# A change to a kernel

A Trainium2 kernel in raw Bass. Each change is traced through the code before it is run; then its result is given, and at the end why.

## The inputs

From the reference program:

~~~python
kernel_name = 'mk_early_fusion_d2_tok_img1024_r4_3d11f0'
~~~

The reference program's inputs, by name, type and shape:

~~~text
x: float32 [16, 3, 128, 128]
txt: float32 [16, 77, 256]
L0_tok_Wp: float32 [256, 768]
L0_tok_b: float32 [256]
L0_attn_Wq: float32 [256, 512]
L0_attn_Wkv: float32 [256, 1024]
L0_attn_Wo: float32 [512, 256]
L0_ffn_w_gate: float32 [256, 8]
L0_ffn_w_gate_up: float32 [8, 256, 2048]
L0_ffn_w_down: float32 [8, 1024, 256]
L1_attn_wq: float32 [256, 256]
L1_attn_wk: float32 [256, 256]
L1_attn_wv: float32 [256, 256]
L1_attn_wo_w: float32 [256, 256]
L1_attn_wo_b: float32 [256]
L1_ffn_attn_mask: bool [1024, 1024]
L1_ffn_Wg: float32 [256, 16]
L1_ffn_Wq: float32 [16, 256, 64]
L1_ffn_bq: float32 [16, 64]
L1_ffn_Wkv: float32 [16, 256, 128]
L1_ffn_bkv: float32 [16, 128]
L1_ffn_Wo: float32 [16, 64, 256]
L1_ffn_bo: float32 [256]
L1_ffn_ln_g: float32 [256]
L1_ffn_ln_b: float32 [256]
~~~

## The kernel

This version passes the check below. Parts that the changes do not touch are left out, as marked.

~~~python
import concourse.bass as bass
from concourse import mybir
from contextlib import ExitStack
IMAGES = 16
PATCHES = 64
TEXT = 77
SEQ = PATCHES + TEXT
D = 256
P = 128
KC = D // P
TILES = -(-IMAGES * SEQ // P)
ROWS = TILES * P
REST = SEQ - P
# ... lines 14 to 16 left out
H1, DH1 = 16, 16
V1 = DH1 + 1
HG = P // DH1
RQ = HG * REST
CH0 = INNER // P
KR = 32
# ... lines 23 to 35 left out
GT = TILES // GROUPS
HT = GT // 2
EXPW = KC * 2 * F + FK * D
# ... lines 39 to 60 left out
def fusion_kernel(nc, patches, txt, pos_table, row_vectors, w_tok, w_qkv0, w_o0, w_gate, w_gu, w_down,
                  w_qkv1, w_o1, rope, w_router, w_qkvf, b_qkvf, w_of, constants, out):
# ... lines 63 to 65 left out
    with ctx:
# ... lines 67 to 71 left out
        def over(name, buffer, at, width):
            return nc.alloc_sbuf_tensor_at(name, [P, width], f32, offset=starts[buffer] + 4 * at)[:, :]
# ... lines 74 to 79 left out
        v1_d = dram("v1_scratch", [ROWS, H1 * V1])
# ... lines 81 to 84 left out
        psum = ctx.enter_context(nc.psum_tensor("psum", [P, 8, 512], f32))
        const = sb("const", [P, C_WIDTH])
        ident = const[:, C_IDENT:C_IDENT + P]
        tri = const[:, C_TRI:C_TRI + P]
        blockones = const[:, C_BLOCK:C_BLOCK + P]
        headmask = const[:, C_HEAD:C_HEAD + 8]
# ... lines 91 to 108 left out
        wexp = sb("wexp", [P, 2 * EXPW])
# ... lines 110 to 118 left out
        work = sb("work", [P, 10024])
# ... lines 120 to 122 left out
        def S(name):
            if name not in sems:
                sems[name] = ctx.enter_context(nc.semaphore(name))
            return sems[name]
        def view(base, at, *shape):
            n = 1
            for x in shape:
                n *= x
            v = base[:, at:at + n]
            if len(shape) == 1:
                return v
            names = "abcd"[:len(shape)]
            return v.rearrange(f"p ({' '.join(names)}) -> p {' '.join(names)}", **dict(zip(names, shape)))
# ... lines 136 to 146 left out
        w0high = view(over("w0_high", "wexp", 0, KC * 3 * INNER), 0, KC, 3 * INNER)
        w0low = view(over("w0_low", "wexp", KC * 3 * INNER, KC * 3 * INNER), 0, KC, 3 * INNER)
# ... lines 149 to 200 left out
        wraw0 = view(wexp, 0, EXPW)
        whigh = over("w_high", "wexp", 0, 2 * EXPW)
# ... lines 203 to 205 left out
        yst = view(work, 8704, 2, D)
        yg = view(big, 0, 2, TILES, D)
        h0_img = h0_d[0:IMAGES * SEQ, :].rearrange("(b n) d -> b n d", n=SEQ)
        qkT1 = view(big, 2 * TILES * D, 4, ROWS)
        vst1 = view(work, 0, 2, H1, V1)
        rp = view(work, 544, 2, 3, P)
# ... lines 212 to 218 stand in the diff
        wr = view(wexp, 6016, 2, SEQ)
        wrT = view(wexp, 6298, 2, 2, RQ)
        avr = view(wexp, 6714, 2, HG, DH1)
        mr = view(wexp, 6970, 2)
        rr = view(wexp, 6972, 2)
        a1r = view(wexp, 6974, 2, 2, DH1)
        wts = view(big, 0, 2, 2, HG * SEQ)
        UNIT = 4 * SEQ
        FIRST_AT, LAST_AT = (0, UNIT + 4 * REST), (4 * P, UNIT)
        wT = view(big, 4512, 2, H1, P)
# ... lines 229 to 234 stand in the diff
        a1T_in = view(wexp, 7200, TILES, D)
        x3 = view(big, TILES * D, TILES, D)
        stg = view(work, 0, GT, 6)
        mvg = view(work, 40, GT, 2)
        rg = view(work, 56, GT)
        lg3 = view(work, 512, TILES, HF)
# ... lines 241 to 249 left out
        wf = view(wexp, 0, 2, KC, 3, 2 * DHF)
        wof = view(wexp, 1536, 2, D)
        bf = view(wexp, 2048, PAIRS, 3)
        hgp = view(wexp, 2072, 2, KC, 2, SEQ)
        qf = view(wexp, 3200, SEQ)
        kf = view(wexp, 3341, SEQ)
        vf = view(wexp, 10500, 2, SEQ)
        ef = view(wexp, 3623, SEQ)
        af = view(wexp, 3764, 2, SEQ)
        mf = view(wexp, 4046, 2)
        rf = view(wexp, 4048, 2)
        aofm = view(wexp, 4052, 2, 2, D)
        aofr = view(wexp, 5076, 2, 2, D)
# ... lines 263 to 270 left out
        def image_columns(x, c, lo, hi, b):
            return x.rearrange("p c (n i) -> p c n i", i=IMAGES)[:, c, lo:hi, ds(b, 1)].rearrange("p n o -> p (n o)")
        def image_rows(rows_d, lo, hi, b):
            return rows_d.rearrange("(n i) c -> n i c", i=IMAGES)[lo:hi, ds(b, 1), :]
# ... lines 275 to 281 left out
        DID = {name: n + 1 for n, name in enumerate((
# ... lines 283 to 287 left out
            "v1_ones",
# ... lines 289 to 297 left out
        def _(sp):
# ... lines 299 to 313 left out
            sp.dma_start(wrout_sb[:, :, :], w_router).then_inc(S("weights_ld"), 16)
# ... lines 315 to 323 left out
            sp.dma_start(wqkv1_sb, w_qkv1).then_inc(S("weights_ld"), 16)
            sp.dma_start(wo1_sb, w_o1).then_inc(S("weights_ld"), 16)
            sp.wait_ge(S("qkT_ready"), 2 * TILES + 2)
            for b in range(IMAGES):
# ... lines 328 to 331 left out
                sp.dma_start(vrest[:, s, :], v0_d[b * SEQ + P:b * SEQ + P + KR, :].unsqueeze(0).to_broadcast([CH0, KR, INNER])).then_inc(S(f"v0_ld{s}"), 16)
            sp.wait_ge(S("dve_did"), DID["tables_ready"])
# ... lines 334 to 339 left out
            for j in range(SLOT_TILES):
# ... lines 341 to 344 left out
                if j == 4:
                    sp.wait_ge(S("dve_did"), DID["moe_tok_ready"])
                    sp.dma_start(tok_d.rearrange("(t p) c -> p t c", p=P), tok[:, :, :]).then_inc(S("h2_st"), 16)
                if 4 <= j < 4 + GROUPS:
                    rows = slice((j - 4) * GT, (j - 3) * GT)
# ... lines 350 to 356 left out
            with sp.Fori(0, TILES // 2) as i:
                for s in range(2):
                    t = 2 * i + s
                    sp.wait_ge(S("qkr_ready"), t + 1)
                    sp.dma_start(rp[:, s, :, :], rope[:, ds(t, 1), :, :].rearrange("p o k n -> p (o k) n")).then_inc(S(f"rp_ld{s}"), 16)
# ... lines 362 to 364 left out
            with sp.Fori(0, IMAGES // 2) as i:
                for s in range(2):
                    b = 2 * i + s
                    sp.wait_ge(S("pv1_ps"), b + 1)
                    sp.dma_start(v1m[:, s, :, :], image_rows(v1_d, 0, P, b).rearrange("n o (h v) -> n (o h) v", h=H1)).then_inc(S(f"v1_ld{s}"), 16)
                    sp.dma_start(vraw[0:RQ, s, :], image_rows(v1_d, P, SEQ, b).rearrange("n o c -> o n c").to_broadcast([HG, REST, H1 * V1])).then_inc(S(f"v1_ld{s}"), 16)
# ... lines 371 to 374 left out
            for n, (lo, hi) in enumerate(A1_CHUNKS):
                sp.dma_start(a1T_in[:, lo:hi, :], ao1_d[lo * P:hi * P, :].rearrange("(t p) d -> p t d", p=P)).then_inc(S(f"aT_ld{n}"), 16)
# ... lines 377 to 407 left out
        def _(pool):
# ... lines 409 to 416 left out
            for n, (at, w_) in enumerate(((0, w_gu[0, :, 0:2048]), (2048, w_gu[0, :, 2048:4096]), (4096, w_down[0, :, :]))):
                pool.wait_ge(S("v0_ps"), 2 * n + 1)
                nc.gpsimd.dma_start(wraw0[:, at:at + 2048], w_).then_inc(S("wexp_ld"), 16)
# ... lines 420 to 426 left out
            pool.wait_ge(S("dve_did"), DID["tables_ready"])
            for e in range(1, EXPERTS):
                at = ((e + 1) % 2) * EXPW
# ... lines 430 to 434 left out
                nc.gpsimd.tensor_copy(f32r(whigh[:, at:at + EXPW]), wraw).then_inc(S("split"), 1)
                pool.wait_ge(S("split"), e + 3)
                nc.gpsimd.tensor_tensor(f32r(wlow[:, at:at + EXPW]), wraw, whigh[:, at:at + EXPW], ALU.subtract).then_inc(S("wexp_ready"), 1)
# ... lines 438 to 440 left out
            pool.wait_ge(S("h2_ld"), 32 * TILES)
            for s in range(2):
                pool.wait_ge(S(f"ys_st{s}"), 16 * ((SLOT_TILES + 1 - s) // 2 + 1))
            for t in range(TILES):
                if t >= RING:
# ... lines 446 to 451 stand in the diff
                for s in range(2):
                    b = 2 * i + s
# ... lines 454 to 465 stand in the diff
                    nc.gpsimd.tensor_tensor(vdiag[:, s, :, :, :], vraw[:, s, :].rearrange("p (g h v) -> p g h v", g=2, h=HG),
                                            restmask.unsqueeze(1).unsqueeze(3).to_broadcast([P, 2, HG, V1]), ALU.mult).then_inc(S("vdiag_ready"), 1)
            pool.wait_ge(S("xn1_ready"), TILES)
            nc.gpsimd.tensor_tensor(h[:, :, :], h[:, :, :], rowv[:, 1, :].unsqueeze(1).to_broadcast([P, TILES, D]), ALU.add).then_inc(S("pool_did"), 1)
            for g in range(GROUPS):
                pool.wait_ge(S("x3_ready"), (g + 1) * GT)
                nc.gpsimd.tensor_tensor(h[:, g * GT:(g + 1) * GT, :], h[:, g * GT:(g + 1) * GT, :], rowv[:, 4, :].unsqueeze(1).to_broadcast([P, GT, D]), ALU.add).then_inc(S("h3_ready"), 1)
# ... lines 473 to 483 left out
        def _(act):
# ... lines 485 to 505 left out
            nc.scalar.activation(f32r(w0high), wqkv_sb, ACT.Copy).then_inc(S("act_did"), 1)
# ... lines 507 to 510 left out
            def keep_qkT(t):
                for a in range(2):
                    act.wait_ge(S("qkT_ps"), 2 * t + a + 5)
                    nc.scalar.activation(qkT[:, 4 * a:4 * a + 4, ds(t * P, P)],
                                         psum[:, 6 + a, :].rearrange("p (k n) -> p k n", k=4), ACT.Copy).then_inc(S("qkT_ready"), 1)
            def keep_xT(t, s):
                act.wait_ge(S("xT_ps"), t + 1)
                nc.scalar.activation(f32r(xTh[:, s, :, :]), psum[:, 5, 0:D].rearrange("p (k n) -> p k n", k=KC), ACT.Copy).then_inc(S("xT_ready"), 1)
            def qkv_step(t, s, i, first=False, last=False):
# ... lines 520 to 523 left out
                nc.scalar.activation(vst[:, s, :], psum[:, 4, :], ACT.Copy).then_inc(S("v0_ready"), 1)
                if not first:
                    act.wait_ge(S("ssum_ready"), t)
                nc.scalar.activation(sq.rearrange("p (a n) -> p a n", a=2), psum[:, 2 * s:2 * s + 2, :], ACT.Square).then_inc(S("sq_ready"), 1)
                if not first:
# ... lines 529 to 532 left out
            qkv_step(0, 0, 0, first=True)
# ... lines 534 to 555 left out
            def keep_vs0(b):
# ... lines 557 to 559 left out
                nc.scalar.activation(vs[:, b % 2, :, :, :].rearrange("p c x n -> p c (x n)"), psum[:, 4:8, 0:2 * SEQ], ACT.Copy).then_inc(S("vs0_kept"), 1)
# ... lines 561 to 571 left out
            def keep_x2T(t, bank):
# ... lines 573 to 575 left out
                nc.scalar.activation(xT[:, :, :, :], psum[:, bank, :].rearrange("p (t k n) -> p t k n", t=2, k=KC), ACT.Copy).then_inc(S("rowsT_ready"), 2)
            def split_first(n):
                act.wait_ge(S("wexp_ld"), 16 * 3)
                w = slice(2048 * n, 2048 * n + 2048)
                nc.scalar.activation(f32r(whigh[:, EXPW:][:, w]), wraw0[:, w], ACT.Copy).then_inc(S("split"), 1)
# ... lines 581 to 598 left out
            act.wait_ge(S("dve_did"), DID["gmix_ready"])
# ... lines 600 to 606 left out
            def keep_xsT(j, s):
                act.wait_ge(S("xsT_ps"), j + 3)
                nc.scalar.activation(f32r(xTh[:, s, :, :]), psum[:, 6, 0:D].rearrange("p (k n) -> p k n", k=KC), ACT.Copy).then_inc(S("xsT_ready"), 1)
# ... lines 610 to 613 left out
            def keep_y(j, s, i):
                act.wait_ge(S("dn_ps"), 2 * j + 4)
                act.wait_ge(S(f"ys_st{s}"), 16 * (i + 1))
                nc.scalar.activation(yst[:, s, :], psum[:, 7, 0:D], ACT.Copy).then_inc(S("y_ready"), 1)
# ... lines 618 to 643 left out
            def keep_qkT1(t):
                act.wait_ge(S("qkT1_ps"), t + 3)
                nc.scalar.activation(qkT1[:, :, ds(t * P, P)], psum[:, 6, :].rearrange("p (k n) -> p k n", k=4), ACT.Copy).then_inc(S("qkT1_ready"), 1)
            def keep_x1T(t, s):
                act.wait_ge(S("rowsT_ps"), ROWS_X1 + t + 3)
                nc.scalar.activation(xT[:, s, :, :], psum[:, 5, 0:D].rearrange("p (k n) -> p k n", k=KC), ACT.Copy).then_inc(S("rowsT_ready"), 1)
            def qkv1_step(t):
# ... lines 651 to 655 left out
                act.wait_ge(S("dve_did"), DID["v1_ones"])
                nc.scalar.activation(vst1[:, s, :, 0:DH1], psum[:, 2 * s + 1, 0:D].rearrange("p (h v) -> p h v", h=H1), ACT.Copy).then_inc(S("v1_ready"), 1)
# ... lines 658 to 673 left out
            for s in range(2):
                act.sem_inc(S(f"a1_st{s}"), 16)
                act.sem_inc(S(f"a1r_st{s}"), 32)
            act.sem_inc(S("wT_ready"), 2)
            act.dma_start(ao1_d[IMAGES * SEQ:ROWS, :], zeros[0:ROWS - IMAGES * SEQ, :]).then_inc(S("zero_st"), 16)
            def exp1(b, s, u):
# ... lines 680 to 692 stand in the diff
                    m = nc.scalar.activation(wr[0:RQ, g, :], psum[0:RQ, 7, g * SEQ:(g + 1) * SEQ], ACT.Exp, bias=mr[0:RQ, g:g + 1],
                                             scale=DH1 ** -0.5, accum_out=rr[0:RQ, g:g + 1])
                m.then_inc(S("wr_ready"), 1)
            def keep_wrT(b):
                act.wait_ge(S("wrT_ps"), b + 1)
                for n, rows in enumerate((P, REST)):
                    m = nc.scalar.activation(wrT[0:rows, n, :, :], psum[0:rows, 7, n * 2 * RQ:(n + 1) * 2 * RQ].rearrange("p (g i) -> p g i", g=2), ACT.Copy)
                m.then_inc(S("wrT_ready"), 1)
            def store_main(b, s):
                act.wait_ge(S("a1_ready"), b + 1)
                act.dma_start(image_rows(ao1_d, 0, P, b).rearrange("n o d -> n (o d)"), a1m[:, s, :, :].rearrange("p h v -> p (h v)")).then_inc(S(f"a1_st{s}"), 16)
            def store_rest(b, s):
                act.wait_ge(S("a1r_ready"), b + 2)
                for g in range(2):
# ... lines 707 to 733 stand in the diff
                s = t % 2
                act.wait_ge(S("rowsT_ps"), ROWS_A1 + t + 3)
                if t >= 2:
                    act.wait_ge(S("product_ps"), PRODUCT_O1 + t + 1)
                nc.scalar.activation(xT[:, s, :, :], psum[:, s, 0:D].rearrange("p (k n) -> p k n", k=KC), ACT.Copy).then_inc(S("rowsT_ready"), 1)
            def root4(p_):
# ... lines 740 to 744 left out
            def keep_x3T(t):
# ... lines 746 to 749 left out
                nc.scalar.activation(x3T[:, s, :, :], psum[:, 5 + s, 0:D].rearrange("p (k n) -> p k n", k=KC), ACT.Copy).then_inc(S("xT_ready"), 1)
# ... lines 751 to 760 left out
            act.wait_ge(S("dve_did"), DID["lg3_ready"])
            nc.scalar.activation(lg3, lg3, ACT.Exp).then_inc(S("act_did"), 1)
            act.sem_inc(S("hgT_ready"), 4)
            with act.Fori(0, TILES // 2) as i:
                for s in range(2):
                    t = 2 * i + s
                    act.wait_ge(S("hg_ps"), t + 5)
                    for k in range(KC):
                        nc.scalar.activation(hgT[:, k, :, ds(t * GB, GB)].rearrange("p h b -> p b h"),
                                             psum[:, s, k * P:(k + 1) * P].rearrange("p (b h) -> p b h", b=GB), ACT.Copy).then_inc(S("hgT_ready"), 1)
# ... lines 771 to 773 left out
            def store_pair(p_):
# ... lines 775 to 777 left out
                act.dma_start(aof_bh[P:SEQ, 2 * p_:2 * p_ + 2, :], aofr[0:REST, s, :, :]).then_inc(S(f"aof_st{s}"), 16)
# ... lines 779 to 786 left out
            def root5(p_):
                act.wait_ge(S("ln_stats"), ROOT_5 + p_ + 1)
                at = 2 * p_ % GT
                nc.scalar.activation(rg[:, at:at + 2], mvg[:, at:at + 2, 1], ACT.Sqrt, bias=eps[:, :]).then_inc(S("ln_root"), 1)
# ... lines 791 to 802 left out
        def _(dve):
            c = Count()
            def step(ins):
                ins.then_inc(S("dve_step"), 1)
                dve.wait_ge(S("dve_step"), c.next())
            def root_tiles(lo, hi, n):
                for t in range(lo, hi):
                    m = nc.vector.bn_aggr(mv[:, t, :], st6[:, t, :])
                step(m)
                step(nc.vector.tensor_scalar(mv[:, lo:hi, 1], mv[:, lo:hi, 1], 1e-5, None, ALU.add))
                dve.sem_inc(S("ln_stats"), 1)
                dve.wait_ge(S("ln_root"), n)
                step(nc.vector.reciprocal(rstd[:, lo:hi], rstd[:, lo:hi]))
# ... lines 816 to 830 left out
            dve.sem_inc(S("dve_did"), 1)
# ... lines 832 to 846 left out
            def qk_step(t, s, ahead=2):
# ... lines 848 to 858 left out
                nc.vector.tensor_tensor(qkn[:, s, :].rearrange("p (g d) -> p g d", d=DH0),
                                        psum[:, 2 * s:2 * s + 2, :].rearrange("p a (g d) -> p (a g) d", d=DH0),
                                        snorm[:, s, :].unsqueeze(2).to_broadcast([P, 16, DH0]), ALU.mult).then_inc(S("qkn_ready"), 1)
# ... lines 862 to 993 left out
            step(nc.vector.tensor_tensor(cmp, total.unsqueeze(2).to_broadcast([P, EXPERTS, TILES]),
                                         q128.unsqueeze(1).to_broadcast([P, EXPERTS, TILES]), ALU.is_gt))
# ... lines 996 to 998 left out
            step(nc.vector.tensor_tensor(sum8, up_to, nt.unsqueeze(1).to_broadcast([P, EXPERTS, EXPERTS]), ALU.mult))
# ... lines 1000 to 1003 left out
            over_j = jm.unsqueeze(2).to_broadcast([P, SLOT_TILES, EXPERTS])
            step(nc.vector.tensor_tensor(cmpj, over_j, endf.unsqueeze(1).to_broadcast([P, SLOT_TILES, EXPERTS]), ALU.is_ge))
            step(nc.vector.tensor_reduce(ej, cmpj, X, ALU.add))
            step(nc.vector.tensor_scalar(moe_tab[:, 0, :], ej[0:1, :], 1.0, None, ALU.add))
            step(nc.vector.tensor_tensor(atj, cmpj, nt.unsqueeze(1).to_broadcast([P, SLOT_TILES, EXPERTS]), ALU.mult))
# ... lines 1009 to 1019 left out
            dve.sem_inc(S("dve_did"), 1)
            step(nc.vector.tensor_tensor(gmix, top2[:, :, 1], top2[:, :, 0], ALU.subtract))
            dve.sem_inc(S("dve_did"), 1)
            step(nc.vector.scalar_tensor_tensor(out=shiftf, in0=startf, scalar=float(P), in1=region, op0=ALU.mult, op1=ALU.subtract))
            step(nc.vector.tensor_tensor(to_ys, oh, shiftf.unsqueeze(1).unsqueeze(2).to_broadcast([P, TILES, 2, EXPERTS]), ALU.mult))
# ... lines 1025 to 1027 left out
            dve.sem_inc(S("dve_did"), 1)
# ... lines 1029 to 1032 left out
            dve.sem_inc(S("dve_did"), 1)
            dve.wait_ge(S("s0_ps"), 2 * IMAGES)
            for n in range(3):
                dve.wait_ge(S("split"), n + 1)
                w = slice(2048 * n, 2048 * n + 2048)
# ... lines 1038 to 1083 left out
            def scale1(p_):
                rows = slice(2 * p_, 2 * p_ + 2)
                dve.wait_ge(S("ln_root"), ROOT_3 + p_ + 1)
                step(nc.vector.reciprocal(rstd[:, rows], rstd[:, rows]))
                nc.vector.scalar_tensor_tensor(out=mv[:, rows, 0], in0=mv[:, rows, 0], scalar=-1.0, in1=rstd[:, rows],
                                               op0=ALU.mult, op1=ALU.mult).then_inc(S("scale_ready"), 1)
            dve.wait_ge(S("h2_ld"), 32 * TILES)
            combine_tile(0)
# ... lines 1092 to 1097 stand in the diff
            stats1(0)
            combine_tile(2)
            scale1(0)
            combine_tile(3)
            stats1(1)
            def rope_step(t):
# ... lines 1104 to 1108 left out
                nc.vector.tensor_tensor(ra, qk, rp[:, s, 0:2, :].unsqueeze(1).to_broadcast([P, 2, 2, P]), ALU.mult)
                step(nc.vector.tensor_tensor(rb, qk, rp[:, s, 1:3, :].unsqueeze(1).to_broadcast([P, 2, 2, P]), ALU.mult))
# ... lines 1111 to 1124 left out
            def less_max(b, s, u):
                base = 2 * (u % 2)
                dve.wait_ge(S("s1_ps"), 4 * b + u + 1)
                sc = psum[:, base:base + 2, 0:2 * SEQ].rearrange("p a (h j) -> p a h j", j=SEQ)
                best = max1[:, u % 2, :]
                step(nc.vector.tensor_reduce(best.rearrange("p (a h) -> p a h", a=2), sc, X, ALU.max))
                for at, lo, n in ((FIRST_AT[u % 2], 0, P), (LAST_AT[u % 2], P, REST)):
                    m = nc.vector.tensor_tensor(wts[:, s, u // 2, at:at + 4 * n].rearrange("p (a h j) -> p a h j", a=2, h=2), sc[:, :, :, lo:lo + n],
                                                best.rearrange("p (a h) -> p a h", a=2).unsqueeze(3).to_broadcast([P, 2, 2, n]), ALU.subtract)
                m.then_inc(S("s1_read"), 1)
            def max_rest(b):
                dve.wait_ge(S("sr_ps"), b + 3)
                step(nc.vector.tensor_reduce(mr[0:RQ, :], psum[0:RQ, 7, 0:2 * SEQ].rearrange("p (g j) -> p g j", g=2), X, ALU.max))
                nc.vector.tensor_scalar(mr[0:RQ, :], mr[0:RQ, :], -(DH1 ** -0.5), None, ALU.mult).then_inc(S("mr_ready"), 1)
            def divide_main(b, s, turn):
                dve.wait_ge(S("pv1_ps"), b + 3)
                dve.wait_ge(S(f"a1_st{s}"), 16 * (turn + 1))
                pv = psum[:, 6, 0:H1 * V1].rearrange("p (h v) -> p h v", v=V1)
                step(nc.vector.reciprocal(rs1, pv[:, :, DH1]))
                nc.vector.tensor_tensor(a1m[:, s, :, :], pv[:, :, 0:DH1], rs1.unsqueeze(2).to_broadcast([P, H1, DH1]), ALU.mult).then_inc(S("a1_ready"), 1)
            def divide_rest(b, s, turn):
                dve.wait_ge(S("avr_ps"), b + 1)
                dve.wait_ge(S(f"a1r_st{s}"), 32 * (turn + 1))
                step(nc.vector.reciprocal(rr[0:RQ, :], rr[0:RQ, :]))
                step(nc.vector.tensor_tensor(avr[0:RQ, :, :, :], psum[0:RQ, 7, 0:2 * P].rearrange("p (g h v) -> p g h v", g=2, h=HG),
                                             restmask[0:RQ, :].unsqueeze(1).unsqueeze(3).to_broadcast([RQ, 2, HG, DH1]), ALU.mult))
                step(nc.vector.tensor_reduce(a1r[0:RQ, s, :, :], avr[0:RQ, :, :, :].rearrange("p g h v -> p g v h"), X, ALU.add))
# ... lines 1152 to 1161 stand in the diff
                divide_rest(b, s, turn)
            less_max(0, 0, 0)
            less_max(0, 0, 1)
            image1_dve(0, 0, 0, first=True)
            with dve.Fori(0, IMAGES // 2 - 1) as i:
                c.enter(i, 18)
# ... lines 1168 to 1183 left out
            def scale3(p_):
                rows = slice(2 * p_, 2 * p_ + 2)
# ... lines 1186 to 1197 left out
            def over16(x):
                return x.unsqueeze(2).to_broadcast([P, TILES, HF])
# ... lines 1200 to 1202 left out
            dve.sem_inc(S("dve_did"), 1)
# ... lines 1204 to 1207 left out
            dve.sem_inc(S("dve_did"), 1)
            dve.wait_ge(S("pe_did"), PROBS_T)
            for rows, lo, n in ((P, 0, 2), (32, 2, 1)):
                def part(x):
                    return x[0:rows, lo * P:(lo + n) * P].rearrange("p (b s) -> p b s", s=IMAGES)
                nb = n * GB
                best = m3[0:rows, lo * GB:lo * GB + nb]
                over = best.unsqueeze(2).to_broadcast([rows, nb, IMAGES])
                images = iota[0:rows, :].unsqueeze(1).to_broadcast([rows, nb, IMAGES])
                step(nc.vector.tensor_copy(part(pT), psum[0:rows, 5, lo * P:(lo + n) * P].rearrange("p (b s) -> p b s", s=IMAGES)))
# ... lines 1218 to 1224 left out
            dve.sem_inc(S("dve_did"), 1)
# ... lines 1226 to 1228 left out
            def select_tile(t, s):
                dve.wait_ge(S("hg_ps"), t + 3)
                nc.vector.tensor_tensor(selb[:, s, :, :], sel[:, t, :].unsqueeze(1).to_broadcast([P, GB, HF]),
                                        headmask.unsqueeze(2).to_broadcast([P, GB, HF]), ALU.mult).then_inc(S("selb_ready"), 1)
# ... lines 1233 to 1268 left out
            def add_out_bias(p_):
                s = p_ % 2
                dve.wait_ge(S(f"aof_st{s}"), 32 * (p_ // 2 + 1))
                for n, (o_, rows, bank) in enumerate(((aofm, P, 4), (aofr, REST, 6))):
                    dve.wait_ge(S("aof_ps"), 2 * p_ + n + 5)
                    nc.vector.tensor_tensor(o_[0:rows, s, :, :], psum[0:rows, bank:bank + 2, 0:D],
                                            rowv[0:rows, 2, :].unsqueeze(1).to_broadcast([rows, 2, D]), ALU.add).then_inc(S("aof_ready"), 1)
# ... lines 1276 to 1293 left out
            def scale5(p_):
                rows = slice(2 * p_ % GT, 2 * p_ % GT + 2)
# ... lines 1296 to 1311 left out
        def _(pe):
# ... lines 1313 to 1323 left out
            pe.wait_ge(S("dve_did"), DID["w0low_ready"])
# ... lines 1325 to 1377 left out
            def weights_of(s, ch, r):
                at = r * 2 * SEQ + ch * SEQ if ch < 2 else Q0 + r * 3 * SEQ + (ch - 2) * SEQ
                return pm[:, s, at:at + SEQ]
            def rest_of(s, r, lo, n):
                at = Q0 + r * 3 * SEQ + 2 * SEQ
                return pm[lo:lo + n, s, at:at + SEQ]
            def values0(b):
# ... lines 1385 to 1389 left out
                for x in range(2):
                    for ch in range(CH0):
                        for r in range(2):
                            hd = 2 * ch + r
                            nc.tensor.matmul(psum[64 * r:64 * r + 64, 4 + ch, x * SEQ:(x + 1) * SEQ], ones[:, 0:DH0] if x else vm[:, s, hd * DH0:(hd + 1) * DH0],
                                             weights_of(s, ch, r), start=(x == 0), stop=False, skip_group_check=True)
                for x in range(2):
                    for ch in range(CH0):
                        for r in range(2):
                            hd, lo = 2 * ch + r, KR * ch
# ... lines 1400 to 1414 left out
            def gate_pair(t, bank, at=D):
                pe.wait_ge(S("rowsT_ready"), ROWS_X2 + t + 2)
                for x in range(2):
                    for k in range(KC):
                        m = nc.tensor.matmul(psum[:, bank, at + x * EXPERTS:at + (x + 1) * EXPERTS], xT[:, x, k, :], wgate_sb[:, k, :], start=(k == 0), stop=(k == KC - 1))
                    m.then_inc(S("gate_ps"), 1)
            def rank_tiles(t, n, bank, at=D + 16):
                pe.wait_ge(S("mask_ready"), t + n)
                o_ = psum[:, bank, at:at + n * EXPERTS]
# ... lines 1424 to 1466 left out
            def xsT_tile(j, s, i):
                pe.wait_ge(S(f"xsl_ld{s}"), 16 * (i + 1))
                pe.wait_ge(S("xTl_ready"), TILES + j + 2)
                for k in range(KC):
                    m = nc.tensor.transpose(psum[:, 6, k * P:(k + 1) * P], xsl[:, s, k * P:(k + 1) * P], ident)
                m.then_inc(S("xsT_ps"), 1)
            def gu_half(n, s, half, at):
                pe.wait_ge(S("hid_ready"), n + 1)
                for a in range(2):
                    for k in range(KC):
                        for n, (x_, w_) in enumerate(((xTh, whigh), (xTl, whigh), (xTh, wlow))):
                            m = nc.tensor.matmul(psum[:, 2 * half + a, :], f32r(x_[:, s, k, :]), f32r(w_[:, ds(at + k * 2 * F + a * F + half * 512, 512)]),
                                                 start=(k == 0 and n == 0), stop=(k == KC - 1 and n == 2))
                m.then_inc(S("gu_ps"), 1)
            def hidT_half(n, half):
                pe.wait_ge(S("hid_ready"), n + 3)
                pe.wait_ge(S("hidT_ready"), n + 1)
                for k in range(4):
                    m = nc.tensor.transpose(psum[:, 4 + half, k * P:(k + 1) * P], hid[:, half, k * P:(k + 1) * P], ident)
                m.then_inc(S("hidT_ps"), 1)
            def down_half(n, half, at):
                pe.wait_ge(S("hidT_ready"), n + 3)
                for k in range(4):
                    for n, (x_, w_) in enumerate(((hidTh, whigh), (hidTl, whigh), (hidTh, wlow))):
                        m = nc.tensor.matmul(psum[:, 7, 0:D], f32r(x_[:, half, k, :]), f32r(w_[:, ds(at + KC * 2 * F + (4 * half + k) * D, D)]),
                                             start=(half == 0 and k == 0 and n == 0), stop=(half == 1 and k == 3 and n == 2))
# ... lines 1493 to 1497 left out
            def expert_tile(j, s, i, ready, before, at, nxt=True, carry=True):
# ... lines 1499 to 1501 left out
                gu_half(2 * j, s, 0, at)
# ... lines 1503 to 1507 left out
                gu_half(2 * j + 1, s, 1, at)
# ... lines 1509 to 1512 left out
            pe.wait_ge(S("dve_did"), DID["tables_ready"])
            xsT_tile(0, 0, 0)
            xsT_tile(1, 1, 0)
            ready, first = expert_of(0), place_of(0)
            pe.wait_ge(S("xTl_ready"), TILES + 3)
            pe.wait_ge(S("wexp_ready"), ready)
            gu_half(0, 0, 0, first)
            gu_half(1, 0, 1, first)
            hidT_half(0, 0)
            LASTJ = SLOT_TILES - 1
            before, ready, at = first, expert_of(1), place_of(1)
            for j in range(1, SLOT_TILES):
                following = expert_tile(j, j % 2, (j + 1) // 2, ready, before, at, nxt=j < LASTJ)
                if following:
                    before, (ready, at) = at, following
            hidT_half(2 * LASTJ + 1, 1)
            pe.wait_ge(S("y_ready"), LASTJ + 2)
            down_half(2 * LASTJ, 0, at)
            down_half(2 * LASTJ + 1, 1, at)
            pe.wait_ge(S("weights_ld"), 16 * 5)
            pe.sem_inc(S("qkT1_ps"), 2)
            def qkT1_tile(t, s):
                pe.wait_ge(S("qkr_ready"), t + 3)
                pe.wait_ge(S("qkT1_ready"), t + 2)
                for k in range(4):
                    m = nc.tensor.transpose(psum[:, 6, k * P:(k + 1) * P], qkr[:, s, k, :], ident)
                m.then_inc(S("qkT1_ps"), 1)
            def x1T_tile(t, s):
                pe.wait_ge(S("xn1_ready"), t + 1)
                pe.wait_ge(S("rowsT_ready"), ROWS_X1 + t + 2)
                for k in range(KC):
                    m = nc.tensor.transpose(psum[:, 5, k * P:(k + 1) * P], xn[:, s, k * P:(k + 1) * P], ident)
                m.then_inc(S("rowsT_ps"), 1)
            def qkv1_tile(t, s, first=False, last=False):
# ... lines 1547 to 1555 left out
                if not first:
                    qkT1_tile(t - 1, 1 - s)
            x1T_tile(0, 0)
            qkv1_tile(0, 0, first=True)
# ... lines 1560 to 1562 left out
            qkv1_tile(TILES - 1, 1, last=True)
            qkT1_tile(TILES - 1, 1)
            pe.sem_inc(S("pv1_ps"), 2)
            pe.sem_inc(S("sr_ps"), 2)
            def scores1(b, s, u):
                if u == 0:
# ... lines 1569 to 1583 stand in the diff
                        m = nc.tensor.transpose(psum[:, bank, hd * P:(hd + 1) * P], wts[:, s, n // 2, at:at + P], ident)
                else:
# ... lines 1586 to 1596 stand in the diff
                m.then_inc(S("pv1_ps"), 1)
            def scores_rest(b, s):
                pe.wait_ge(S("a1r_ready"), b + 1)
                for g in range(2):
                    m = nc.tensor.matmul(psum[0:RQ, 7, g * SEQ:(g + 1) * SEQ], qblk[:, s, g, :], image_columns(qkT1, 2 + g, 0, SEQ, b), start=True, stop=True)
                m.then_inc(S("sr_ps"), 1)
            def transpose_rest(b):
                pe.wait_ge(S("wr_ready"), b + 1)
                for n, (rows, lo) in enumerate(((P, 0), (REST, P))):
                    for g in range(2):
                        m = nc.tensor.transpose(psum[0:rows, 7, (2 * n + g) * RQ:(2 * n + g + 1) * RQ], wr[0:RQ, g, lo:lo + rows], ident[0:RQ, 0:RQ])
                m.then_inc(S("wrT_ps"), 1)
            def values_rest(b, s):
                pe.wait_ge(S("wrT_ready"), b + 1)
                for g in range(2):
                    o_ = psum[0:RQ, 7, g * P:(g + 1) * P].rearrange("p (h v) -> p h v", h=HG)
                    nc.tensor.matmul(o_, wrT[:, 0, g, :], v1m[:, s, HG * g:HG * (g + 1), 0:DH1], start=True, stop=False)
                    m = nc.tensor.matmul(o_, wrT[0:REST, 1, g, :],
                                         vraw[0:REST, s, :].rearrange("p (h v) -> p h v", h=H1)[:, HG * g:HG * (g + 1), 0:DH1], start=False, stop=True)
# ... lines 1616 to 1635 stand in the diff
            scores1(0, 0, 1)
            image1(0, 0, 0, first=True)
            with pe.Fori(0, IMAGES // 2 - 1) as i:
# ... lines 1639 to 1645 stand in the diff
                for n, (lo, hi) in enumerate(A1_CHUNKS):
                    if t == lo:
                        pe.wait_ge(S(f"aT_ld{n}"), 16)
                if t >= 2:
                    pe.wait_ge(S("rowsT_ready"), ROWS_A1 + t + 1)
                for k in range(KC):
                    m = nc.tensor.transpose(psum[:, s, k * P:(k + 1) * P], a1T_in[:, t, k * P:(k + 1) * P], ident)
# ... lines 1653 to 1660 left out
            def x3T_tile(t):
# ... lines 1662 to 1665 left out
                for k in range(KC):
                    m = nc.tensor.transpose(psum[:, 5 + s, k * P:(k + 1) * P], x3[:, t, k * P:(k + 1) * P], ident)
# ... lines 1668 to 1683 left out
            pe.wait_ge(S("dve_did"), DID["pr3_ready"])
            pr3 = lg3.rearrange("p t e -> p (t e)")
            for n, cols in enumerate((P, P, 32)):
                m = nc.tensor.transpose(psum[0:cols, 5, n * P:(n + 1) * P], pr3[:, n * P:n * P + cols], ident)
            m.then_inc(S("pe_did"), 1)
            pe.wait_ge(S("dve_did"), DID["oT_ready"])
            for n, rows in enumerate((P, P, 32)):
                m = nc.tensor.transpose(psum[:, 6, n * P:n * P + rows], oT[0:rows, n * P:(n + 1) * P], ident[0:rows, 0:rows])
# ... lines 1692 to 1695 left out
            for t in range(TILES):
# ... lines 1697 to 1703 left out
                nc.tensor.transpose(psum[:, 2 + s, 0:P], selm, ident).then_inc(S("hg_ps"), 1)
# ... lines 1705 to 1715 left out
            def heads_out(p_):
# ... lines 1717 to 1720 left out
                for lo, n, bank in ((0, P, 4), (P, REST, 6)):
                    for r in range(2):
                        m = nc.tensor.matmul(psum[0:n, bank + r, 0:D], af[64 * r:64 * r + 64, s, lo:lo + n], wof[64 * r:64 * r + 64, s, :], start=True, stop=True)
# ... lines 1724 to 1734 left out
            for t in range(TILES):
                if t >= GT:
                    pe.wait_ge(S("y_read"), t - GT + 1)
                nc.tensor.matmul(psum[:, t % GT, 0:D], ident, x3[:, t, :], start=True, stop=False)
# ... lines 1739 to 1742 left out
def shape_constants():
    import numpy as np
    c = np.zeros((P, C_WIDTH), np.float32)
    r = np.arange(P)
    c[:, C_IDENT:C_IDENT + P] = np.eye(P)
    c[:, C_TRI:C_TRI + P] = r[:, None] < r[None, :]
    c[:, C_BLOCK:C_BLOCK + P] = r[:, None] // DHF == r[None, :] // DHF
    c[:, C_HEAD:C_HEAD + 8] = r[:, None] // 16 == np.arange(8)
    c[:, C_IOTA:C_IOTA + 16] = np.arange(16)
    c[:, C_TILE:C_TILE + SLOT_TILES] = np.arange(SLOT_TILES)
    c[:, C_Q128:C_Q128 + TILES] = P * np.arange(TILES)
    c[:, C_REST:C_REST + 8] = (r[:, None] // REST == np.arange(8))
    c[:, C_REGION:C_REGION + EXPERTS] = REGION * np.arange(EXPERTS)
    c[:, C_FIRST:C_FIRST + EXPERTS] = EXPERTS - np.arange(EXPERTS)
    c[:, C_UPTO:C_UPTO + EXPERTS * EXPERTS] = (np.arange(EXPERTS)[None, :] <= np.arange(EXPERTS)[:, None]).reshape(-1)
    grid = np.arange(8)
    hp, wp = (g.reshape(-1).astype(np.float32) for g in np.meshgrid(grid, grid, indexing="ij"))
    quarter = D // 4
    factor = np.float32(10000.0) ** (np.arange(quarter, dtype=np.float32) / quarter)
    a, b = hp[:, None] / factor, wp[:, None] / factor
    pos = np.concatenate([np.sin(a), np.cos(a), np.sin(b), np.cos(b)], -1).astype(np.float32)
    pos = np.concatenate([pos, pos])
    freqs = np.exp(np.arange(0, D, 2, dtype=np.float32) * np.float32(-np.log(10000.0) / D))
    ang = (np.arange(ROWS) // IMAGES).astype(np.float32)[:, None] * freqs
    cs = np.stack([np.cos(ang), np.sin(ang), np.cos(ang)], 1).astype(np.float32)
    rope = np.ascontiguousarray(cs.reshape(TILES, P, 3, P).transpose(1, 0, 2, 3))
    return c, pos, rope
def layouts(i):
    import numpy as np
    def chunks(w):
        return np.ascontiguousarray(w.reshape(-1, P, w.shape[-1]).transpose(1, 0, 2))
    i = {k: np.asarray(v) for k, v in i.items()}
    c, pos, rope = shape_constants()
# ... lines 1776 to 1782 stand in the diff
    qkvf = qkvf.reshape(PAIRS, 2, KC, P, 3, DHF).transpose(0, 3, 2, 4, 1, 5).reshape(PAIRS, P, KC * 3 * 2 * DHF)
    bf = np.stack([i["L1_ffn_bq"], i["L1_ffn_bkv"][:, :DHF], i["L1_ffn_bkv"][:, DHF:]], 1)
    bf = bf.reshape(PAIRS, 2, 3, DHF).transpose(1, 3, 0, 2).reshape(P, PAIRS * 3)
    rowv = np.stack([i["L0_tok_b"], i["L1_attn_wo_b"], i["L1_ffn_bo"], i["L1_ffn_ln_g"], i["L1_ffn_ln_b"]])
    gu = i["L0_ffn_w_gate_up"].reshape(EXPERTS, KC, P, 2 * F).transpose(0, 2, 1, 3)
    dn = i["L0_ffn_w_down"].reshape(EXPERTS, FK, P, D).transpose(0, 2, 1, 3)
    a = {
        "patches": x.transpose(2, 1, 0, 3), "txt": i["txt"], "pos_table": pos,
# ... lines 1791 to 1797 stand in the diff
def kernel(**inputs):
    import numpy as _np
    import concourse.bacc as _bacc
    from concourse import mybir as _mybir
    from concourse.bass_utils import run_bass_kernel_spmd as _run
# ... lines 1803 to 1812 left out
~~~

## The check

Each version is built for the chip and then run in the instruction-level simulator with its race detector on. The run must end, and the outputs must be finite and agree with the reference within bounds. A version can fail by a data race, a semaphore race, a deadlock, NaN or inf, wrong values, a read of memory that it has not written, or a refusal by the build. The simulator fills memory that was never written with NaN and refuses most reads of bytes that still belong to an earlier tile.

## Change 1, to the kernel above

~~~diff
--- before.py
+++ after.py
@@ -212,7 +212,9 @@
         ra = view(work, 1312, 2, 2, P)
         rb = view(work, 1824, 2, 2, P)
         qkr = view(work, 2336, 2, 4, P)
-        kblk = view(wexp, 0, 2, 2, HG, SEQ)
+        kblk = view(wexp, 0, 2, 2, HG // 2, SEQ)
+        quarter = view(wexp, 2256, HG // 2)
+        unit_mask = view(wexp, 2264, HG)
         vraw = view(wexp, 4512, 2, 2 * HG * V1)
         vdiag = view(wexp, 5056, 2, 2, HG, V1)
         qblk = view(wexp, 5600, 2, 2, RQ)
@@ -229,6 +231,8 @@
         wTr = view(big, 8608, 2, 2, P)
         q1 = view(work, 3360, 2, 2, P)
         v1m = view(work, 3924, 2, H1, V1)
+        vT = view(work, 0, 4, P)
+        strips = ident.rearrange("p (c d) -> p c d", c=4)[:, :, 0:V1]
         a1m = view(work, 5012, 2, H1, DH1)
         max1 = view(work, 6036, 2, 4)
         rs1 = view(work, 6052, H1)
@@ -446,6 +450,7 @@
                     pool.wait_ge(S("combined"), t - RING + 1)
                 for k in range(2):
                     nc.gpsimd.indirect_dma_start(yg[:, k, t, :], None, ys_d, bass.IndirectOffsetOnAxis(ys_slot[:, t, k:k + 1], 0)).then_inc(S(f"xs_st{t % RING}"), 16)
+            pool.wait_ge(S("dve_did"), DID["v1_ones"])
             pool.wait_ge(S("qkT1_ready"), TILES + 2)
             nc.gpsimd.memset(vraw, 0.0).then_inc(S("pool_did"), 1)
             with pool.Fori(0, IMAGES // 2) as i:
@@ -454,12 +459,12 @@
                     pool.wait_ge(S("sr_ps"), b + 1)
                     nc.gpsimd.tensor_copy(q1[:, s, :, :], qkT1.rearrange("p c (n i) -> p c n i", i=IMAGES)[:, 0:2, 0:P, ds(b, 1)].rearrange("p c n o -> p c (n o)"))
                     for g in range(2):
-                        nc.gpsimd.tensor_tensor(kblk[:, s, g, :, :], image_columns(qkT1, 2 + g, 0, SEQ, b).unsqueeze(1).to_broadcast([P, HG, SEQ]),
-                                                headmask.unsqueeze(2).to_broadcast([P, HG, SEQ]), ALU.mult)
+                        nc.gpsimd.tensor_tensor(kblk[:, s, g, :, :], image_columns(qkT1, 2 + g, 0, SEQ, b).unsqueeze(1).to_broadcast([P, HG // 2, SEQ]),
+                                                quarter.unsqueeze(2).to_broadcast([P, HG // 2, SEQ]), ALU.mult)
                     for g in range(2):
                         m = nc.gpsimd.tensor_tensor(qblk[:, s, g, :].rearrange("p (h i) -> p h i", h=HG),
                                                     image_columns(qkT1, g, P, SEQ, b).unsqueeze(1).to_broadcast([P, HG, REST]),
-                                                    headmask.unsqueeze(2).to_broadcast([P, HG, REST]), ALU.mult)
+                                                    unit_mask.unsqueeze(2).to_broadcast([P, HG, REST]), ALU.mult)
                     m.then_inc(S("q1_ready"), 1)
                     pool.wait_ge(S(f"v1_ld{s}"), 32 * (i + 1))
                     pool.wait_ge(S("pv1_ps"), b + 1)
@@ -680,13 +685,17 @@
                 act.wait_ge(S("s1_read"), 4 * b + u + 3)
                 w = wts[:, s, u // 2, (u % 2) * UNIT:(u % 2 + 1) * UNIT]
                 nc.scalar.activation(w, w, ACT.Exp, scale=DH1 ** -0.5).then_inc(S("p1_ready"), 1)
-            def keep_wT(b, s, n):
-                act.wait_ge(S("wT_ps"), 5 * b + n + 1)
+            def keep_wT(b, s, n, first=False):
+                act.wait_ge(S("wT_ps"), n + 1 if first else 6 * b + n + (n > 0))
+                bank = 4 + (n if first else (n == 0) + (n > 0) * n) % 2
                 if n < 4:
-                    m = nc.scalar.activation(wT[:, s, 4 * n:4 * n + 4, :], psum[:, 4 + (5 * s + n) % 2, :].rearrange("p (h i) -> p h i", h=4), ACT.Copy)
+                    m = nc.scalar.activation(wT[:, s, 4 * n:4 * n + 4, :], psum[:, bank, :].rearrange("p (h i) -> p h i", h=4), ACT.Copy)
                 else:
-                    m = nc.scalar.activation(wTr[0:RQ, s, :, :], psum[0:RQ, 4 + (5 * s + n) % 2, 0:2 * P].rearrange("p (g i) -> p g i", g=2), ACT.Copy)
+                    m = nc.scalar.activation(wTr[0:RQ, s, :, :], psum[0:RQ, bank, 0:2 * P].rearrange("p (g i) -> p g i", g=2), ACT.Copy)
                 m.then_inc(S("wT_ready"), 1)
+            def keep_vT(b):
+                act.wait_ge(S("wT_ps"), 6 * b + 1)
+                nc.scalar.activation(vT, psum[:, 4, :].rearrange("p (c i) -> p c i", c=4), ACT.Copy).then_inc(S("wT_ready"), 1)
             def exp_rest(b):
                 act.wait_ge(S("mr_ready"), b + 1)
                 for g in range(2):
@@ -707,27 +716,31 @@
                     act.dma_start(image_rows(ao1_d, P, SEQ, b)[:, :, g * P:(g + 1) * P].rearrange("q o (h d) -> (o h) q d", h=HG), a1r[0:RQ, s, g, :]).then_inc(S(f"a1r_st{s}"), 16)
             def image1_act(b, s, first=False, last=False):
                 exp1(b, s, 1)
-                keep_wT(b, s, 0)
+                keep_wT(b, s, 0, first)
                 if not first:
                     store_rest(b - 1, 1 - s)
                 exp1(b, s, 2)
-                keep_wT(b, s, 1)
+                if not first:
+                    keep_vT(b)
+                keep_wT(b, s, 1, first)
+                exp1(b, s, 3)
+                exp_rest(b)
                 if not first:
                     store_main(b - 1, 1 - s)
-                exp1(b, s, 3)
-                exp_rest(b)
-                keep_wT(b, s, 2)
+                keep_wT(b, s, 2, first)
                 if not last:
                     exp1(b + 1, 1 - s, 0)
                 keep_wrT(b)
-                keep_wT(b, s, 3)
-                keep_wT(b, s, 4)
+                keep_wT(b, s, 3, first)
+                keep_wT(b, s, 4, first)
             exp1(0, 0, 0)
             image1_act(0, 0, first=True)
             with act.Fori(0, IMAGES // 2 - 1) as i:
                 image1_act(2 * i + 1, 1)
                 image1_act(2 * i + 2, 0)
             image1_act(IMAGES - 1, 1, last=True)
+            act.wait_ge(S("wT_ps"), 6 * IMAGES)
+            nc.scalar.activation(vT, psum[:, 5, :].rearrange("p (c i) -> p c i", c=4), ACT.Copy).then_inc(S("wT_ready"), 1)
             store_rest(IMAGES - 1, 1)
             store_main(IMAGES - 1, 1)
             def keep_a1T(t):
@@ -1092,6 +1105,8 @@
             for s in range(2):
                 m = nc.vector.memset(vst1[:, s, :, DH1:V1], 1.0)
             step(m)
+            step(nc.vector.tensor_tensor(quarter, headmask[:, 0:HG // 2], headmask[:, HG // 2:HG], ALU.add))
+            step(nc.vector.tensor_copy(unit_mask.rearrange("p (u a h) -> p u a h", u=2, a=2), headmask.rearrange("p (a u h) -> p u a h", a=2, u=2)))
             dve.sem_inc(S("dve_did"), 1)
             dve.sem_inc(S("qkr_ready"), 2)
             combine_tile(1)
@@ -1152,10 +1167,10 @@
                 nc.vector.tensor_tensor(a1r[0:RQ, s, :, :], a1r[0:RQ, s, :, :], rr[0:RQ, :].unsqueeze(2).to_broadcast([RQ, 2, DH1]), ALU.mult).then_inc(S("a1r_ready"), 1)
             def image1_dve(b, s, turn, first=False, last=False):
                 less_max(b, s, 2)
+                less_max(b, s, 3)
+                max_rest(b)
                 if not first:
                     divide_main(b - 1, 1 - s, turn if s else turn - 1)
-                less_max(b, s, 3)
-                max_rest(b)
                 if not last:
                     less_max(b + 1, 1 - s, 0)
                     less_max(b + 1, 1 - s, 1)
@@ -1569,15 +1584,15 @@
                     pe.wait_ge(S("q1_ready"), b + 1)
                 pe.wait_ge(S("s1_read"), 4 * b + u + 1)
                 for r in range(2):
-                    lo = 4 * (u % 2) + 2 * r
-                    m = nc.tensor.matmul(psum[:, 2 * (u % 2) + r, 0:2 * SEQ], q1[:, s, u // 2, :],
-                                         kblk[:, s, u // 2, lo:lo + 2, :].rearrange("p h j -> p (h j)"), start=True, stop=True)
+                    half = slice(64 * r, 64 * r + 64)
+                    m = nc.tensor.matmul(psum[:, 2 * (u % 2) + r, 0:2 * SEQ], q1[half, s, u // 2, :],
+                                         kblk[half, s, u // 2, 2 * (u % 2):2 * (u % 2) + 2, :].rearrange("p h j -> p (h j)"), start=True, stop=True)
                 m.then_inc(S("s1_ps"), 1)
-            def transpose1(b, s, n):
+            def transpose1(b, s, n, first=False):
                 if n < 4:
                     pe.wait_ge(S("p1_ready"), 4 * b + n + 1)
-                pe.wait_ge(S("wT_ready"), 5 * b + n + 1)
-                bank = 4 + (5 * s + n) % 2
+                pe.wait_ge(S("wT_ready"), n + 1 if first else 6 * b + n + (n > 0))
+                bank = 4 + (n if first else (n == 0) + (n > 0) * n) % 2
                 if n < 4:
                     for hd in range(4):
                         at = FIRST_AT[n % 2] + hd * P
@@ -1586,11 +1601,16 @@
                     for g in range(2):
                         m = nc.tensor.transpose(psum[0:RQ, bank, g * P:(g + 1) * P], wts[:, s, g, LAST_AT[0]:LAST_AT[0] + RQ], ident)
                 m.then_inc(S("wT_ps"), 1)
-            def values1(b, s):
-                pe.wait_ge(S("wT_ready"), 5 * b + 7)
+            def values1(s, bank):
+                for hd in range(H1):
+                    c, quad = hd % 4, hd // 4
+                    m = nc.tensor.matmul(psum[KR * c:KR * c + V1, bank, quad * P:(quad + 1) * P], v1m[:, s, hd, :], wT[:, s, hd, :], start=True, stop=True)
+                m.then_inc(S("wT_ps"), 1)
+            def select1(b, s):
                 pe.wait_ge(S("vdiag_ready"), b + 1)
-                for hd in range(H1):
-                    nc.tensor.matmul(psum[:, 6, hd * V1:(hd + 1) * V1], wT[:, s, hd, :], v1m[:, s, hd, :], start=(hd == 0), stop=False, skip_group_check=True)
+                for quad in range(4):
+                    nc.tensor.matmul(psum[:, 6, quad * 4 * V1:(quad + 1) * 4 * V1].rearrange("p (c v) -> p c v", c=4), vT[:, quad, :], strips,
+                                     start=(quad == 0), stop=False, skip_group_check=True)
                 for g in range(2):
                     m = nc.tensor.matmul(psum[:, 6, g * HG * V1:(g + 1) * HG * V1], wTr[0:RQ, s, g, :],
                                          vdiag[0:RQ, s, g, :, :].rearrange("p h v -> p (h v)"), start=False, stop=(g == 1), skip_group_check=True)
@@ -1616,20 +1636,24 @@
                 m.then_inc(S("avr_ps"), 1)
             def image1(b, s, turn, first=False, last=False):
                 scores1(b, s, 2)
-                transpose1(b, s, 0)
+                transpose1(b, s, 0, first)
                 if not first:
-                    values1(b - 1, 1 - s)
+                    pe.wait_ge(S("wT_ready"), 6 * b + 1)
+                    values1(1 - s, 4)
                 scores1(b, s, 3)
-                transpose1(b, s, 1)
+                transpose1(b, s, 1, first)
+                if not first:
+                    pe.wait_ge(S("wT_ready"), 6 * b + 3)
+                    select1(b - 1, 1 - s)
                 scores_rest(b, s)
                 if not last:
                     scores1(b + 1, 1 - s, 0)
-                transpose1(b, s, 2)
+                transpose1(b, s, 2, first)
                 transpose_rest(b)
                 if not last:
                     scores1(b + 1, 1 - s, 1)
-                transpose1(b, s, 3)
-                transpose1(b, s, 4)
+                transpose1(b, s, 3, first)
+                transpose1(b, s, 4, first)
                 pe.wait_ge(S(f"v1_ld{s}"), 32 * (turn + 1))
                 values_rest(b, s)
             scores1(0, 0, 0)
@@ -1639,7 +1663,10 @@
                 image1(2 * i + 1, 1, i)
                 image1(2 * i + 2, 0, i + 1)
             image1(IMAGES - 1, 1, IMAGES // 2 - 1, last=True)
-            values1(IMAGES - 1, 1)
+            pe.wait_ge(S("wT_ready"), 6 * IMAGES)
+            values1(1, 5)
+            pe.wait_ge(S("wT_ready"), 6 * IMAGES + 2)
+            select1(IMAGES - 1, 1)
             pe.wait_ge(S("weights_ld"), 16 * 5)
             def a1T_tile(t):
                 s = t % 2
@@ -1776,7 +1803,8 @@
     x = i["x"].reshape(IMAGES, 3, 8, 16, 8, 16).transpose(1, 3, 5, 0, 2, 4).reshape(PK, P, 8, P)
     wp = i["L0_tok_Wp"].reshape(D, 16, 16, 3).transpose(3, 1, 2, 0).reshape(768, D)
     even_odd = np.concatenate([np.arange(0, D, 2), np.arange(1, D, 2)])
-    qkv1 = np.concatenate([i["L1_attn_wq"][even_odd].T, i["L1_attn_wk"][even_odd].T, i["L1_attn_wv"].T], 1)
+    by_unit = np.arange(D).reshape(2, 2, 2, 2, DH1).transpose(0, 2, 1, 3, 4).reshape(D)
+    qkv1 = np.concatenate([i["L1_attn_wq"][even_odd].T, i["L1_attn_wk"][even_odd].T, i["L1_attn_wv"][by_unit].T], 1)
     wq = i["L1_ffn_Wq"]
     wkv = i["L1_ffn_Wkv"]
     qkvf = np.stack([wq, wkv[..., :DHF], wkv[..., DHF:]], 2)
@@ -1791,7 +1819,7 @@
         "row_vectors": np.broadcast_to(rowv, (P, 5, D)), "w_tok": chunks(wp),
         "w_qkv0": chunks(np.concatenate([i["L0_attn_Wq"], i["L0_attn_Wkv"]], 1)), "w_o0": chunks(i["L0_attn_Wo"]),
         "w_gate": chunks(i["L0_ffn_w_gate"]), "w_gu": gu.reshape(EXPERTS, P, KC * 2 * F), "w_down": dn.reshape(EXPERTS, P, FK * D),
-        "w_qkv1": chunks(qkv1), "w_o1": chunks(i["L1_attn_wo_w"].T), "rope": rope, "w_router": chunks(i["L1_ffn_Wg"]),
+        "w_qkv1": chunks(qkv1), "w_o1": chunks(i["L1_attn_wo_w"].T[by_unit]), "rope": rope, "w_router": chunks(i["L1_ffn_Wg"]),
         "w_qkvf": qkvf, "b_qkvf": bf, "w_of": i["L1_ffn_Wo"].reshape(PAIRS, P, D), "constants": c,
     }
     return {k: np.ascontiguousarray(v) for k, v in a.items()}
~~~

### Trace

1. Hunks in order.
- Views: `kblk` shrinks to [2,2,4,141]; new `quarter` (wexp 2256) and `unit_mask` (wexp 2264).
- Views: new `vT` (work 0, 512 wide) and `strips` over `ident`.
- Pool: a wait on `dve_did` for `v1_ones`; `kblk` and `qblk` use the new masks.
- ACT: `keep_wT` counts and banks, new `keep_vT`, moved `store_main`, `exp1(b,3)` and `exp_rest`, a tail copy from bank 5.
- DVE: two mask steps; `divide_main` moves behind `max_rest`.
- PE: `scores1` with K=64, `transpose1` counts and banks, `values1` split into `values1` (bank 4 or 5) and `select1` (bank 6), tail calls.
- Host: `by_unit` on the wv rows and on the rows of wo.T.

2. Head order. HG=8, REST=13, RQ=104. `quarter[:, j]` = headmask j plus j+4, so on partitions 64r.. `kblk` slot j keeps head 4r+j. `scores1` unit u, half r, slot h takes j = 2(u%2)+h: head 8g+4r+2(u%2)+h stored at position 8g+4(u%2)+2r+h. `by_unit` reshapes (g,a,b,h) and transposes to (g,b,a,h): position (g,b,a,h) holds head 8g+4a+2b+h, with b=u%2, a=r. They agree. `unit_mask[4u+2a+h]` = `headmask[4a+2u+h]`, the same map for the rest rows. wo.T rows take the same permutation. Values are consistent.

3. Sizes: `kblk` is 2·2·4·141 = 2256 floats, ending where `quarter` starts; `quarter` ends at 2260 and `unit_mask` at 2272, below `vraw` at 4512.

4. Does the DVE write of the masks hit expert weights still in use? `whigh` lies over wexp 0..12288, and expert 7 uses at = (8%2)·EXPW = 0. The masks are written after `combine_tile(0)`, whose body is left out, but it consumes `yg`. The Pool gathers it only after `ys_st{s}` reaches the count of every slot tile, so all y are stored and the PE reads finished. The Pool copies precede those matmuls through `wexp_ready`. The write is late enough.

5. Who reads the masks first? Pool, behind `pool.wait_ge(S("dve_did"), DID["v1_ones"])`; each DVE mask op is a `step` that waits for its own completion before the `sem_inc`. The wait stands after the gather loop, so it cannot block `combine_tile(0)`. Later wexp views (`hgp` at 2072) replace bytes that were `kblk` before. Pool's last mask read carries `q1_ready` 16, which PE waits for before image 15 scores, so whatever protected `kblk` follows it.

6. `wT_ps`. Image 0 gives 1..5. At image b≥1 the count starts at 6b-1: transpose 0 gives 6b, `values1` 6b+1, transposes 1..4 give 6b+2..6b+5. ACT waits 6b, 6b+1, 6b+2, 6b+3, 6b+4, 6b+5 in that order. For b=1: 6,7,8,9,10,11. For b=15 the last is 95, and the tail `values1` makes 96 = `6 * IMAGES`. Exact.

7. `wT_ready` starts at 2; image 0 ends at 7 = 6·1+1. Image b: keep0 6b+2, vT 6b+3, keep1 6b+4, keep2 6b+5, keep3 6b+6, keep4 6b+7. Banks: T0 5, values 4, T1 5, T2 4, T3 5, T4 4. Each writer needs the previous reader of its bank: T0 waits 6b (keep3 of b-1), values 6b+1 (keep4), T1 6b+2, T2 6b+3, T3 6b+4, T4 6b+5. All match. Image 0 ends T3 in 5, T4 in 4, so b=1 joins properly. Tail: `values1(1,5)` waits 96 = keep3(15), the last reader of bank 5; `select1` waits 98, after keep4 (97) and vT (98).

8. Is `wT`, `wTr` or `vT` overwritten early? keep0(b+1) waits 6(b+1), a transpose issued after `values1(b-1)`. keep_vT(b+1) waits for `values1(b)`, issued after `select1(b-1)`. keep4(b+1) is later still. The Trainium skill states that MATMULs start and complete in program order, so these waits cover the older reads.

9. `vT` lies over `vst1`. The first vT write waits `wT_ps` 7, after PE waited `v1_ld0`, whose load reads what `vst1` stored; the store's own wait is left out. `stg` at work 0 comes only after O1 products, behind `select1(15)`.

10. `values1` writes partitions 32c..32c+16 while `keep_vT` reads all 128. Are rows 32c+17..32c+31 unwritten or NaN? Bank 4 received full 128×512 transposes T0 and T2 of image 0, and bank 5 likewise T1 and T3. The Trainium skill says `first_mm` clears bits, not data, so the stale rows are finite. `strips` keeps columns 32c..32c+16 of the identity, so those rows meet zero weights. Output column (4·quad+c)·17+v is head position hd, the order `vdiag` adds to. Only quad 0 has `start`; other columns find clear bits, overwrite, then the `vdiag` matmuls add. Correct.

11. Array legality. The four column tiles start at 0/32/64/96 with 17 columns and K=128, and write one bank on disjoint quadrants, which the Trainium skill allows for column tiles. `scores1` row tiles 0 and 64 go to banks 2(u%2)+0 and +1, so no two row tiles share a bank concurrently; `s1_read` separates reuse.

12. Bank 6: can `select1(b-1)` overwrite what `divide_main(b-2)` still reads, now that the latter moved? In the loop `scores1(b,3)` waits for `less_max(b,1)`, which DVE issues after `divide_main(b-2)`. The tail lacks such a `less_max`: `divide_main(14)` follows `max_rest(15)`. However ACT's `store_main(14)` waits `a1_ready` 15 before keep2(15), and `select1(15)` needs `wT_ready` 98. Closed.

13. Cycle search, image b: PE reaches `select1(b-1)` with exp1(b,1), exp1(b,2) and keep_vT, needing only `less_max(b,2)`. Then `scores_rest`, `max_rest`, `divide_main(b-1)` (pv1_ps b+2 met), `less_max(b+1,0)`. ACT's `exp_rest` precedes `store_main`, so `transpose_rest` gets `wr_ready`. No cycle. DVE steps stay 9 per image, 18 per trip.

14. Reuse of `kblk`, `q1`, `vdiag`, `v1m`: `sr_ps` b+1 means `scores_rest(b-2)`, after all its scores; `pv1_ps` b+1 means `select1(b-2)`, after its `values1` and `values_rest`. Closed.

15. No fault found. The riskiest new access is the tail rewrite of bank 6, closed by `act.wait_ge(S("a1_ready"), b + 1)` ahead of keep2 together with PE's wait for `6 * IMAGES + 2`. The forecast is that it passes; left over are names or waits in unprinted lines.

Verdict before the run: it passes the check (chance of passing: 87 in 100).

### Result

The version passed the check. It also gave the right result on a Trainium2 chip.

## Why change 1 passed

A near version failed with a semaphore race:

~~~text
SemaphoreRace: Activation (I-3071) waits for semaphore $221 wT_ps >= 1, which can be met by PE (I-17316) (incremented it to 1) and also by PE (I-17317) (incremented it to 2): on hardware the wait may pass after either.
~~~

From that version to this one (the hunks that bear on the fault; 3 others are left out):

~~~diff
--- before.py
+++ after.py
@@ -686,8 +686,7 @@
                 w = wts[:, s, u // 2, (u % 2) * UNIT:(u % 2 + 1) * UNIT]
                 nc.scalar.activation(w, w, ACT.Exp, scale=DH1 ** -0.5).then_inc(S("p1_ready"), 1)
-            def keep_wT(b, s, n):
-                at = 6 * b + (n + 1 if n else 0)
-                act.wait_ge(S("wT_ps"), at + 1)
-                bank = 4 + (n + 1 if n else 0) % 2
+            def keep_wT(b, s, n, first=False):
+                act.wait_ge(S("wT_ps"), n + 1 if first else 6 * b + n + (n > 0))
+                bank = 4 + (n if first else (n == 0) + (n > 0) * n) % 2
                 if n < 4:
                     m = nc.scalar.activation(wT[:, s, 4 * n:4 * n + 4, :], psum[:, bank, :].rearrange("p (h i) -> p h i", h=4), ACT.Copy)
@@ -718,23 +717,21 @@
             def image1_act(b, s, first=False, last=False):
                 exp1(b, s, 1)
-                keep_wT(b, s, 0)
+                keep_wT(b, s, 0, first)
                 if not first:
                     store_rest(b - 1, 1 - s)
                 exp1(b, s, 2)
-                if first:
-                    act.sem_inc(S("wT_ready"), 1)
-                else:
+                if not first:
                     keep_vT(b)
-                keep_wT(b, s, 1)
+                keep_wT(b, s, 1, first)
                 exp1(b, s, 3)
                 exp_rest(b)
                 if not first:
                     store_main(b - 1, 1 - s)
-                keep_wT(b, s, 2)
+                keep_wT(b, s, 2, first)
                 if not last:
                     exp1(b + 1, 1 - s, 0)
                 keep_wrT(b)
-                keep_wT(b, s, 3)
-                keep_wT(b, s, 4)
+                keep_wT(b, s, 3, first)
+                keep_wT(b, s, 4, first)
             exp1(0, 0, 0)
             image1_act(0, 0, first=True)
@@ -1592,9 +1589,9 @@
                                          kblk[half, s, u // 2, 2 * (u % 2):2 * (u % 2) + 2, :].rearrange("p h j -> p (h j)"), start=True, stop=True)
                 m.then_inc(S("s1_ps"), 1)
-            def transpose1(b, s, n):
+            def transpose1(b, s, n, first=False):
                 if n < 4:
                     pe.wait_ge(S("p1_ready"), 4 * b + n + 1)
-                pe.wait_ge(S("wT_ready"), 6 * b + (n + 1 if n else 0) + 1)
-                bank = 4 + (n + 1 if n else 0) % 2
+                pe.wait_ge(S("wT_ready"), n + 1 if first else 6 * b + n + (n > 0))
+                bank = 4 + (n if first else (n == 0) + (n > 0) * n) % 2
                 if n < 4:
                     for hd in range(4):
@@ -1640,24 +1637,22 @@
             def image1(b, s, turn, first=False, last=False):
                 scores1(b, s, 2)
-                transpose1(b, s, 0)
-                if first:
-                    pe.sem_inc(S("wT_ps"), 1)
-                else:
-                    pe.wait_ge(S("wT_ready"), 6 * b + 2)
-                    values1(1 - s, 5)
+                transpose1(b, s, 0, first)
+                if not first:
+                    pe.wait_ge(S("wT_ready"), 6 * b + 1)
+                    values1(1 - s, 4)
                 scores1(b, s, 3)
-                transpose1(b, s, 1)
+                transpose1(b, s, 1, first)
                 if not first:
-                    pe.wait_ge(S("wT_ready"), 6 * b + 4)
+                    pe.wait_ge(S("wT_ready"), 6 * b + 3)
                     select1(b - 1, 1 - s)
                 scores_rest(b, s)
                 if not last:
                     scores1(b + 1, 1 - s, 0)
-                transpose1(b, s, 2)
+                transpose1(b, s, 2, first)
                 transpose_rest(b)
                 if not last:
                     scores1(b + 1, 1 - s, 1)
-                transpose1(b, s, 3)
-                transpose1(b, s, 4)
+                transpose1(b, s, 3, first)
+                transpose1(b, s, 4, first)
                 pe.wait_ge(S(f"v1_ld{s}"), 32 * (turn + 1))
                 values_rest(b, s)
~~~

The easiest place to break is the handshake between PE and ACT on `wT_ps` and `wT_ready`, because image 0 has no previous image and therefore no `values1`.

The near version kept six counts per image and filled the missing one with `pe.sem_inc(S("wT_ps"), 1)` straight after `transpose1(b, s, 0)`. Its `keep_wT` waits for `at + 1`, which is 1 for b = 0, n = 0. This is the message's `wT_ps >= 1`. The two PE increments it names are likely the one attached to the last transpose and the filler.

The Trainium skill's PSUM page gives the deciding rule: a semaphore op runs on the sequencer, which waits only for dispatch. The filler can therefore raise the count to 1 while the transposes still run, and ACT could copy bank 4 too early (on a chip, not run).

This version has no filler. `n + 1 if first else 6 * b + n + (n > 0)` lets image 0 make five counts, 1 to 5. Every `wT_ps` increment is `m.then_inc(S("wT_ps"), 1)` on a transpose or matmul. Image 1 then starts at 6, and the tail `values1` makes 96 = `6 * IMAGES`. ACT's matching filler on `wT_ready` is gone too, so image 0 ends at 7 = 6·1 + 1.

The trace in hindsight. Steps 6 and 7 decided it: their counts give every wait one definite increment, and 6 to 11 for image 1, 95, 96 and 98 recount exactly.

Step 6 counts the increments but does not say that each `wT_ps` increment is attached to a PE instruction, the point on which the near version failed. Step 4 rests on the left-out body of `combine_tile`, and step 9 on the left-out store of `vst1`. The pass settles both doubts for the checker, along with the stale rows of step 10 and the bank 6 tail of step 12.

To carry over. When a first trip lacks one producer of a counted semaphore, check whether the gap is filled by a standalone increment beside an instruction-attached one on the same engine. Unless the engine has first waited for that instruction's completion or drained, a filler issued after it is not ordered behind its completion, so a wait for the first count can be met by either.
